# A change to a kernel

A Trainium2 kernel in raw Bass. Each change is traced through the code before it is run; then its result is given, and at the end why.

## The inputs

From the reference program:

~~~python
kernel_name = 'mk_adj_resnorm_d1_adj_r2_fb7ef5'
~~~

The reference program's inputs, by name, type and shape:

~~~text
x: float32 [128, 128, 384]
adj: float32 [128, 128, 128]
L0_gnn_Wl: float32 [2, 384, 384]
L0_gnn_bl: float32 [2, 384]
L0_gnn_Ws: float32 [2, 384, 384]
L0_gnn_bs: float32 [2, 384]
L0_gnn_Wr: float32 [2, 384, 384]
L0_gnn_br: float32 [2, 384]
L0_gnn_ln_w: float32 [2, 384]
L0_gnn_ln_b: float32 [2, 384]
~~~

## The kernel

This version passes the check below. Parts that the changes do not touch are left out, as marked.

~~~python
from contextlib import ExitStack
import concourse.bass as bass
from concourse import mybir
F32 = mybir.dt.float32
F32R = mybir.dt.float32r
ALU = mybir.AluOpType
ACT = mybir.ActivationFunctionType
AX = mybir.AxisListType
P = 128
B = 32
UP, LOW, SELF = range(3)
HI, LO = range(2)
TERMS = [(HI, HI), (LO, HI), (HI, LO)]
NEGMAX, EXPSUM, ADJSUM, DENOM, DIAG, COLS = range(6)
ATTN_EPS = 1e-10
GNN_EPS = 1e-12
OUT_EPS = 1e-5
MOST = 3.4e38
def graph_block(nc: bass.Bass, xT: bass.AP, x: bass.AP, adj: bass.AP, WT: bass.AP, bias: bass.AP,
                gain_cols: bass.AP, shift_cols: bass.AP, gain_row: bass.AP, shift_row: bass.AP, out: bass.AP):
    G, N, D = x.shape
    C = D // P
    assert N == P and D == C * P and G % 4 == 0 and G >= 16
    SCALE = float(D) ** -0.5
    FIRST, LAST = 8, G - 4
    UNROLL = 4
    END = G + 5
    with ExitStack() as ctx:
        def sb(name, shape, dtype=F32):
            return ctx.enter_context(nc.sbuf_tensor(name, shape, dtype))
# ... lines 31 to 34 left out
        w_raw = sb("w_raw", [P, 2, 3, C, D])
        w = sb("w", [P, 2, 3, 2, C, D], F32R)
        bias_all = sb("bias_all", [P, 2, 3, D])
        gain1 = sb("gain1", [P, C])
        shift1 = sb("shift1", [P, C])
        gain2 = sb("gain2", [P, D])
        shift2 = sb("shift2", [P, D])
        ident = sb("ident", [P, P])
        ident_r = sb("ident_r", [P, P], F32R)
        sides = sb("sides", [P, 2, P])
        neg_half = sb("neg_half", [P, 1])
        xt_raw = sb("xt_raw", [P, 2, C, N])
        xn = sb("xn", [P, 2, D])
        adj_tile = [sb("adj_layer1", [P, 2, N]), sb("adj_layer2", [P, 2, N])]
        hT = [sb("hT_layer1", [P, 2, 2, C, N], F32R), sb("hT_layer2", [P, 2, 2, C, N], F32R)]
        cross = [sb(f"cross{k}", [P, N], F32R) for k in (1, 2)]
        U = [sb(f"scores{k}", [P, N]) for k in (1, 2)]
        A = [sb(f"attn{k}", [P, N]) for k in (1, 2)]
        diag_scratch = [sb(f"diag_scratch{k}", [P, N]) for k in (1, 2)]
        AT = [sb(f"attnT{k}", [P, 2, N]) for k in (1, 2)]
        AT_split = [sb(f"attnT_split{k}", [P, 2, 2, N], F32R) for k in (1, 2)]
        A_blocks = sb("attn_blocks", [P, 2, 2, N])
        AT_whole = sb("attnT_whole", [P, 2, N])
        rows_blocks = sb("rows_blocks", [P, D])
        rowsT = sb("rowsT", [P, C, N])
        proj = [sb(f"proj{k}", [P, 3, D]) for k in (1, 2)]
        proj_split = [sb(f"proj_split{k}", [P, 2, 2, D], F32R) for k in (1, 2)]
        gathered = sb("gathered", [P, D])
        normed = sb("normed", [P, D])
        stats6 = sb("stats6", [P, 3, 6])
        rows = [sb(f"rows{k}", [P, 2, COLS]) for k in (1, 2)]
        y = sb("y", [P, D])
        moments = sb("moments", [P, 3, 2])
        neg_mean = sb("neg_mean", [P, 3])
        eps_units = [sb(f"eps_units{k}", [P, 2]) for k in (1, 2)]
        veps = sb("veps", [P, 3])
        rstd = sb("rstd", [P, 3])
        nbias = sb("nbias", [P, 3])
        o = sb("o", [P, 2, D])
        p_proj = bank("p_proj", [P, 3, 512])
        p_gather = [bank("p_gather1", [P, 512]), bank("p_gather2", [P, 512])]
        p_score = [bank("p_score1", [P, 4, N]), bank("p_score2", [P, 4, N])]
        E = [p_score[0][:, 2, :], p_score[1][:, 2, :]]
        p_rows = bank("p_rows", [P, 4, N])
        p_attnT = p_rows[:, 3, :]
# ... lines 80 to 86 stand in the diff
        s_const = sem("s_const")
        s_xt = [sem("s_xt_even"), sem("s_xt_odd")]
        s_xn = [sem("s_xn_even"), sem("s_xn_odd")]
        s_adj = [[sem("s_adj1_even"), sem("s_adj1_odd")], [sem("s_adj2_even"), sem("s_adj2_odd")]]
        s_out = [sem("s_out_even"), sem("s_out_odd")]
        s_attn_out = [sem("s_attn_out_even"), sem("s_attn_out_odd")]
        s_attn_in = [sem("s_attn_in_even"), sem("s_attn_in_odd")]
        s_rows_out = [sem("s_rows_out_even"), sem("s_rows_out_odd")]
# ... lines 95 to 103 left out
        s_lo = per_layer("s_lo")
        s_parts = per_layer("s_parts")
        s_score = per_layer("s_score")
        s_cross = per_layer("s_cross")
        s_negmax = per_layer("s_negmax")
        s_exp = per_layer("s_exp")
        s_attn = per_layer("s_attn")
        s_diag = per_layer("s_diag")
        s_denom2 = per_layer("s_denom2")
        s_attn_blocks = per_layer("s_attn_blocks")
        s_attnT = sem("s_attnT")
        s_side = per_layer("s_side")
        s_side_hi = per_layer("s_side_hi")
        s_side_lo = per_layer("s_side_lo")
# ... lines 118 to 122 left out
        s_proj_lo = per_layer("s_proj_lo")
        s_gather = per_layer("s_gather")
        s_whole = per_layer("s_whole")
        s_stats = per_layer("s_stats")
        s_moments = per_layer("s_moments")
        s_veps = per_layer("s_veps")
        s_rstd = per_layer("s_rstd")
        s_nbias = sem("s_nbias")
        s_normed = sem("s_normed")
        s_rows_blocks = sem("s_rows_blocks")
        s_normedT = sem("s_normedT")
        s_relu = sem("s_relu")
        s_scaled = sem("s_scaled")
        s_shifted = sem("s_shifted")
        s_y = sem("s_y")
# ... lines 138 to 143 left out
        def live(i, b):
            return not isinstance(i, int) or 0 <= b < G
        def done(eng, s, b):
            if not isinstance(b, int) or b >= 0:
                eng.wait_ge(s, b + 1)
        def moved(eng, pair, b, slot):
# ... lines 150 to 158 stand in the diff
            first = 0 if live(i, i + 1) and not direct(i, 0, i + 1) else 1
            last = 2 if live(i, i - 3) and not direct(i, 1, i - 3) else 1
            return first, last
        def done_apart(eng, s, b):
            count = b + 1 if isinstance(b, int) else eng.snap(b + 1)
            eng.wait_ge(s_setup, 5)
            eng.wait_ge(s, count)
        def low_projections(op, eng, k, b):
            done(eng, s_proj_hi[k], b)
            op.tensor_tensor(proj_split[k][:, LO], proj[k][:, UP:LOW + 1, :],
# ... lines 169 to 174 stand in the diff
            for i in range(FIRST):
                iteration(i, i % 2)
            with eng.Fori(FIRST, LAST - UNROLL + 1, UNROLL) as i:
                for n in range(UNROLL):
                    iteration(i + n, n % 2)
            for i in range(LAST, END):
                iteration(i, i % 2)
        def col(tile, slot, k):
            return tile[:, slot, k:k + 1]
        block = ctx.enter_context(nc.Block())
        @block.sync
        def _(sp):
            for b in (0, 1, 2):
                if b == 2:
                    done(sp, s_lo[0], 0)
                sp.dma_start(xt_raw[:, b % 2], xT[b]).then_inc(s_xt[b % 2], 16)
                if b == 0:
                    for which in range(3):
                        sp.dma_start(w_raw[:, 0, which], WT[0, :, which]).then_inc(s_w[0][which], 16)
                if b < 2:
                    sp.dma_start(adj_tile[0][:, b], adj[b]).then_inc(s_adj[0][b], 16)
                if b == 1:
                    sp.dma_start(bias_all[:, 0], bias[0].partition_broadcast(P)).then_inc(s_bias[0], 16)
                    for which in range(3):
                        sp.dma_start(w_raw[:, 1, which], WT[1, :, which]).then_inc(s_w[1][which], 16)
                    sp.dma_start(bias_all[:, 1], bias[1].partition_broadcast(P)).then_inc(s_bias[1], 16)
                    sp.dma_start(gain1[:], gain_cols).then_inc(s_const, 16)
                    sp.dma_start(shift1[:], shift_cols).then_inc(s_const, 16)
                    sp.dma_start(gain2[:], gain_row.partition_broadcast(P)).then_inc(s_const, 16)
# ... lines 204 to 216 stand in the diff
            def load_attn(i, slot):
# ... lines 218 to 231 stand in the diff
                                 blocks[s][:, first:last]).then_inc(s_attn_in[slot], 16)
# ... lines 233 to 247 stand in the diff
            sp.dma_start(adj_tile[0][:, 0], adj[2]).then_inc(s_adj[0][0], 16)
            def iteration(i, p):
                q = 1 - p
                if live(i, i + 3):
                    done(sp, s_lo[0], i + 1)
                    sp.dma_start(xt_raw[:, q], xT[i + 3]).then_inc(s_xt[q], 16)
                if live(i, i - 1):
                    done(sp, s_attn[1], i - 3)
                    sp.dma_start(adj_tile[1][:, q], adj[i - 1]).then_inc(s_adj[1][q], 16)
                if live(i, i - 1) and not direct_rows(i, i - 1):
                    store_rows(i - 1, q)
                store_attn(i, p)
                if live(i, i - 3):
# ... lines 261 to 267 stand in the diff
                    sp.dma_start(adj_tile[0][:, q], adj[i + 3]).then_inc(s_adj[0][q], 16)
                if live(i, i - 5):
                    done(sp, s_o, i - 5)
                    sp.dma_start(out[i - 5], o[:, q]).then_inc(s_out[q], 16)
            run(sp, iteration)
            moved(sp, s_out, G - 2, 0)
            moved(sp, s_out, G - 1, 1)
        @block.tensor
        def _(pe):
            def score_step(k, slot, n):
                return nc.tensor.matmul(p_score[k][:, HI:LO + 1, :], hT[k][:, slot, HI, n, :],
                                        hT[k][:, slot, HI:LO + 1, n, :], start=(n == 0), stop=(n == C - 1))
            def project_step(k, slot, which, n):
                c, (mv, st) = n // 3, TERMS[n % 3]
                return nc.tensor.matmul(p_proj[:, which, 0:D], hT[k][:, slot, st, c, :],
                                        w[:, k, which, mv, c, :], start=(n == 0), stop=(n == 8))
            def project_and_score(i, k, b, slot, other, b_other, slot_other, b_before, first, last_part,
                                  b_gather=None):
                project, score = live(i, b), live(i, b_other)
                if project:
                    before, b_last = (1 - k, b_before) if live(i, b_before) else (k, b - 1)
                    done(pe, s_biased[before], b_last)
                for n in range(18):
                    if project:
                        if isinstance(b, int) and b == 0 and n % 3 == 0:
                            pe.wait_ge(s_w_lo[k], n // 3 + 1)
                        last = project_step(k, slot, UP + n // 9, n % 9)
                    if score and n == first:
                        done(pe, s_lo[other], b_other)
                        done(pe, s_diag[other], b_other - 1)
                    if score and n >= first and (n - first) % 2 == 0 and (n - first) // 2 < C:
                        step = score_step(other, slot_other, (n - first) // 2)
                        if (n - first) // 2 == C - 1:
                            step.then_inc(s_parts[other], 1)
                    if b_gather is not None and n == 16:
                        gather(k, b_gather)
                    if score and n == last_part:
                        done(pe, s_cross[other], b_other)
                        nc.tensor.matmul(p_score[other][:, HI, :], cross[other][:], ident_r[:], start=False,
                                         stop=True, skip_group_check=True).then_inc(s_score[other], 1)
                if project:
                    last.then_inc(s_proj[k], 1)
                    if direct(i, k, b):
                        done(pe, s_attn[k], b)
                        if k == 1:
                            done(pe, s_lo[1], G - 1)
                        nc.tensor.transpose(p_attnT, A[k][:], ident[:]).then_inc(s_attnT, 1)
                    done(pe, s_self_biased[before], b_last)
                    if isinstance(b, int) and b == 0:
                        pe.wait_ge(s_w_lo[k], 3 * C)
                    for n in range(9):
                        last = project_step(k, slot, SELF, n)
                    last.then_inc(s_self[k], 1)
# ... lines 321 to 330 stand in the diff
            pe.wait_ge(s_setup, 5)
            pe.wait_ge(s_ident_r, 1)
            pe.wait_ge(s_ident_p, 2)
# ... lines 334 to 354 stand in the diff
        @block.vector
        def _(dve):
            def row_moments(k, b, slot):
                done(dve, s_self_biased[k], b)
# ... lines 359 to 368 stand in the diff
                done(dve, s_moments[k], b)
                done(dve, s_denom2[k], b)
                return nc.vector.tensor_scalar(veps[:, k:k + 1], eps_units[k][:, slot:slot + 1], GNN_EPS,
                                               moments[:, k, 1:2], ALU.mult, ALU.add)
            def normalise_layer1(i, q):
                row_moments(0, i - 1, q)
# ... lines 375 to 398 stand in the diff
                nc.vector.bn_aggr(moments[:, 2], stats6[:, 2]).then_inc(s_y_moments, 1)
                done(dve, s_y_moments, b)
                nc.vector.tensor_scalar(veps[:, 2:3], moments[:, 2, 1:2], OUT_EPS, None, ALU.add)
                nc.vector.tensor_scalar(neg_mean[:, 2:3], moments[:, 2, 0:1], -1.0, None,
                                        ALU.mult).then_inc(s_y_veps, 1)
            def low_rows(b, slot):
                done(dve, s_hi[1], b)
                nc.vector.tensor_tensor(hT[1][:, slot, LO], relu_T, hT[1][:, slot, HI].bitcast(F32),
                                        ALU.subtract).then_inc(s_lo[1], 1)
            def add_bias(k, b, sides_too):
                if isinstance(b, int) and b == 0:
                    dve.wait_ge(s_bias[k], 16)
                if sides_too:
                    done(dve, s_proj[k], b)
                    nc.vector.tensor_tensor(proj[k][:, UP:LOW + 1, :], p_proj[:, UP:LOW + 1, 0:D],
                                            bias_all[:, k, UP:LOW + 1, :], ALU.add).then_inc(s_biased[k], 1)
                else:
                    done(dve, s_self[k], b)
                    nc.vector.tensor_tensor(proj[k][:, SELF, :], p_proj[:, SELF, 0:D],
                                            bias_all[:, k, SELF, :], ALU.add).then_inc(s_self_biased[k], 1)
            def scaled_scores(k, b, slot):
                nc.vector.tensor_tensor_reduce(U[k][:], p_score[k][:, HI, :], cross[k][:].bitcast(F32), -SCALE,
                                               MOST, ALU.add, ALU.min,
                                               col(rows[k], slot, NEGMAX)).then_inc(s_negmax[k], 1)
            def mask(i, k, b, slot):
                done(dve, s_exp[k], b)
                moved(dve, s_adj[k], b, slot)
                nc.vector.tensor_tensor_reduce(A[k][:], E[k], adj_tile[k][:, slot, :], 1.0, 0.0, ALU.mult,
                                               ALU.add, col(rows[k], slot, ADJSUM)).then_inc(s_attn[k], 1)
                done(dve, s_attn[k], b)
                if not direct(i, k, b):
                    nc.vector.transpose(A_blocks[:, 1 - slot, k], A[k][:]).then_inc(s_attn_blocks[k], 1)
            def diagonal(k, b, slot):
                done(dve, s_attn[k], b)
                nc.vector.tensor_tensor_reduce(diag_scratch[k][:], A[k][:], ident_p[k], 1.0, 0.0, ALU.mult,
                                               ALU.add, col(rows[k], slot, DIAG)).then_inc(s_diag[k], 1)
            def block_rows(b):
# ... lines 436 to 442 stand in the diff
                dve.wait_ge(s_w_hi[k][which], 1)
                nc.vector.tensor_tensor(w[:, k, which, LO], w_raw[:, k, which],
                                        w[:, k, which, HI].bitcast(F32), ALU.subtract).then_inc(s_w_lo[k], C)
            dve.wait_ge(s_setup, 5)
            nc.vector.tensor_copy(ident_r[:], ident[:]).then_inc(s_ident_r, 1)
            for k in range(2):
                nc.vector.tensor_copy(ident_p[k], ident[:]).then_inc(s_ident_p, 1)
            dve.wait_ge(s_ident_p, 2)
            dve.wait_ge(s_w[0][UP], 16)
            for c in range(C):
                nc.vector.tensor_copy(w[:, 0, UP, HI, c], w_raw[:, 0, UP, c]).then_inc(s_w_hi[0][UP], 1)
                dve.wait_ge(s_w_hi[0][UP], c + 1)
                nc.vector.tensor_tensor(w[:, 0, UP, LO, c], w_raw[:, 0, UP, c],
                                        w[:, 0, UP, HI, c].bitcast(F32), ALU.subtract).then_inc(s_w_lo[0], 1)
            low_weights(0, LOW)
            done(dve, s_score[0], 0)
            scaled_scores(0, 0, 0)
            low_weights(0, SELF)
            mask(0, 0, 0, 0)
# ... lines 462 to 520 stand in the diff
            def cross_scores(k, b):
                done(act, s_parts[k], b)
                nc.scalar.activation(cross[k][:], p_score[k][:, LO, :], ACT.Copy).then_inc(s_cross[k], 1)
            def exponentials(k, b, slot):
                done(act, s_negmax[k], b)
                nc.scalar.activation(E[k], U[k][:], ACT.Exp, bias=col(rows[k], slot, NEGMAX),
                                     scale=-1.0, accum_out=col(rows[k], slot, EXPSUM)).then_inc(s_exp[k], 1)
            def high_sides(k, b):
                done(act, s_side[k], b)
                done(act, s_gather[k], b - 1)
                nc.scalar.activation(AT_split[k][:, HI], AT[k][:], ACT.Copy).then_inc(s_side_hi[k], 1)
            def high_projections(k, b):
                done(act, s_biased[k], b)
                nc.scalar.activation(proj_split[k][:, HI], proj[k][:, UP:LOW + 1, :],
                                     ACT.Copy).then_inc(s_proj_hi[k], 1)
            def normalise(which, rows_in, rows_out, s_rows):
                nc.scalar.activation(rows_out, rows_in, ACT.Identity, bias=nbias[:, which:which + 1],
                                     scale=rstd[:, which:which + 1]).then_inc(s_rows, 1)
            def relu_rows(i, b, slot):
                if isinstance(i, int) and b == 0:
                    act.wait_ge(s_const, 64)
                done(act, s_lo[1], b - 1)
                if direct_rows(i, b):
                    done(act, s_normedT, 0)
                    rows_in = relu_T
                else:
                    act.wait_ge(s_rows_in[slot], (b - slot) * 32 + 64)
                    rows_in = rowsT[:]
                for c in range(C):
# ... lines 550 to 555 stand in the diff
            def squared_denominators(k, b, slot):
                done(act, s_attn[k], b)
                nc.scalar.activation(eps_units[k][:, slot:slot + 1], col(rows[k], slot, EXPSUM), ACT.Square,
                                     bias=col(rows[k], slot, ADJSUM), scale=ATTN_EPS).then_inc(s_denom2[k], 1)
            def finish(i, q):
                moved(act, s_out, i - 7, q)
                done(act, s_y_nbias, i - 5)
                normalise(2, y[:], o[:, q, :], s_o)
            def high_input(b, slot):
                moved(act, s_xt, b, slot)
                done(act, s_self[0], b - 2)
                nc.scalar.activation(hT[0][:, slot, HI], xt_raw[:, slot], ACT.Copy).then_inc(s_hi[0], 1)
            def high_weights(k, which):
                act.wait_ge(s_w[k][which], 16)
                nc.scalar.activation(w[:, k, which, HI], w_raw[:, k, which],
                                     ACT.Copy).then_inc(s_w_hi[k][which], 1)
            high_input(0, 0)
            cross_scores(0, 0)
            high_weights(0, LOW)
            high_weights(0, SELF)
            exponentials(0, 0, 0)
            squared_denominators(0, 0, 0)
            def iteration(i, p):
                q = 1 - p
                if isinstance(i, int) and i == 0:
# ... lines 581 to 588 stand in the diff
                    done(act, s_nbias, i - 1)
# ... lines 590 to 618 stand in the diff
        def _(pool):
            def cut_sides(k, b):
                nc.gpsimd.tensor_tensor(AT[k][:], AT_whole[:, k].unsqueeze(1).broadcast_to([P, 2, N]), sides[:],
                                        ALU.mult).then_inc(s_side[k], 1)
            def low_sides(k, b):
                done(pool, s_side_hi[k], b)
                nc.gpsimd.tensor_tensor(AT_split[k][:, LO], AT[k][:], AT_split[k][:, HI].bitcast(F32),
                                        ALU.subtract).then_inc(s_side_lo[k], 1)
            def reciprocal_root(which):
                return nc.gpsimd.tensor_tensor(rstd[:, which:which + 1], veps[:, which:which + 1], neg_half[:],
                                               ALU.pow)
            def negative_bias(which):
                return nc.gpsimd.tensor_tensor(nbias[:, which:which + 1], neg_mean[:, which:which + 1],
                                               rstd[:, which:which + 1], ALU.mult)
            def deviation_layer1(b):
                done(pool, s_veps[0], b)
# ... lines 635 to 637 left out
            def deviation_layer2(b):
                done(pool, s_veps[1], b)
# ... lines 640 to 645 left out
            def low_input(b, slot):
                done(pool, s_hi[0], b)
                nc.gpsimd.tensor_tensor(hT[0][:, slot, LO], xt_raw[:, slot], hT[0][:, slot, HI].bitcast(F32),
                                        ALU.subtract).then_inc(s_lo[0], 1)
            nc.gpsimd.memset(ident[:], 0.0).then_inc(s_setup, 1)
# ... lines 651 to 653 left out
            nc.gpsimd.affine_select(out=ident[:], in_=ident[:], compare_op=ALU.not_equal, fill=1.0, base=0,
                                    pattern=[[-1, P]], channel_multiplier=1).then_inc(s_setup, 1)
            nc.gpsimd.affine_select(out=sides[:, UP, :], in_=sides[:, UP, :], compare_op=ALU.is_gt, fill=0.0,
                                    base=0, pattern=[[-1, P]], channel_multiplier=1).then_inc(s_setup, 1)
            nc.gpsimd.affine_select(out=sides[:, LOW, :], in_=sides[:, LOW, :], compare_op=ALU.is_gt,
# ... lines 659 to 662 left out
            def iteration(i, p):
                q = 1 - p
                if isinstance(i, int) and i == 0:
                    low_input(1, 1)
                if live(i, i - 4) and not by_vector(i, 1, i - 4):
                    low_projections(nc.gpsimd, pool, 1, i - 4)
                if attn_layers(i - 1)[0] < attn_layers(i - 1)[1]:
                    pool.wait_ge(s_attn_in[q], attn_moves(i - 1, q) * 4)
# ... lines 671 to 689 left out
def kernel(x, adj, L0_gnn_Wl, L0_gnn_bl, L0_gnn_Ws, L0_gnn_bs, L0_gnn_Wr, L0_gnn_br, L0_gnn_ln_w, L0_gnn_ln_b):
# ... lines 691 to 693 left out
    G, N, D = x.shape
    C = D // P
# ... lines 696 to 716 left out
~~~

## The check

Each version is built for the chip and then run in the instruction-level simulator with its race detector on. The run must end, and the outputs must be finite and agree with the reference within bounds. A version can fail by a data race, a semaphore race, a deadlock, NaN or inf, wrong values, a read of memory that it has not written, or a refusal by the build. The simulator fills memory that was never written with NaN and refuses most reads of bytes that still belong to an earlier tile.

## Change 1, to the kernel above

~~~diff
--- before.py
+++ after.py
@@ -80,7 +80,10 @@
         ident_p = [p_score[0][:, 3, :], p_score[1][:, 3, :]]
         attn_mem = [nc.dram_tensor(f"attn_mem_{slot}", (P, 2, N), F32, kind="Internal").ap() for slot in range(2)]
         rows_mem = [nc.dram_tensor(f"rows_mem_{slot}", (P, D), F32, kind="Internal").ap() for slot in range(2)]
-        ctx_rows = [gathered[:], p_gather[1][:, 0:D]]
+        def home(k, b):
+            return p_gather[0] if k == 0 or isinstance(b, int) and b == G - 1 else p_gather[1]
+        def ctx_rows(k, b):
+            return gathered[:] if k == 0 else home(k, b)[:, 0:D]
         relu_T = p_rows[:, 0:C, :]
         s_w = [[sem(f"s_w{k}_{name}") for name in ("up", "low", "self")] for k in (1, 2)]
         s_bias = [sem("s_bias1"), sem("s_bias2")]
@@ -150,9 +153,9 @@
             if not isinstance(b, int) or b >= 0:
                 eng.wait_ge(pair[slot], (b - slot) * 8 + 16)
         def attn_moves(i, slot):
-            return (i - slot) * 8 + 16
+            return (i - slot) * 8 + (16 if slot == 1 else 0)
         def direct(i, k, b):
-            return isinstance(i, int) and (b == 0 if k == 0 else G - 2 <= b < G)
+            return isinstance(i, int) and (0 <= b < 2 if k == 0 else G - 2 <= b < G)
         def direct_rows(i, b):
             return isinstance(i, int) and b == G - 1
         def attn_layers(i):
@@ -169,6 +172,8 @@
                              proj_split[k][:, HI].bitcast(F32), ALU.subtract).then_inc(s_proj_lo[k], 1)
         def last_graph(i):
             return isinstance(i, int) and i == G + 2
+        def draining(i):
+            return isinstance(i, int) and i >= G
         def by_vector(i, k, b):
             return isinstance(i, int) and (0 <= b < 2 if k == 0 else G - 2 <= b < G)
         def run(eng, iteration):
@@ -204,13 +209,10 @@
                     sp.dma_start(shift2[:], shift_row.partition_broadcast(P)).then_inc(s_const, 16)
             def store_attn(i, slot):
                 first, last = attn_layers(i)
-                blocks1, blocks2 = i + 1, i - 2
-                if not isinstance(i, int):
-                    blocks1, blocks2 = sp.snap(blocks1), sp.snap(blocks2)
                 if first == 0:
-                    sp.wait_ge(s_attn_blocks[0], blocks1)
-                if last == 2:
-                    sp.wait_ge(s_attn_blocks[1], blocks2)
+                    sp.wait_ge(s_attn_blocks[0], i)
+                elif last == 2:
+                    sp.wait_ge(s_attn_blocks[1], i - 2)
                 if first < last:
                     sp.dma_start(attn_mem[slot][:, first:last], A_blocks[:, slot, first:last]).then_inc(
                         s_attn_out[slot], 16)
@@ -218,14 +220,7 @@
                 first, last = attn_layers(i)
                 if first == last:
                     return
-                moves, cut1, cut2 = attn_moves(i, slot), i + 1, i - 3
-                if not isinstance(i, int):
-                    moves, cut1, cut2 = sp.snap(moves), sp.snap(cut1), sp.snap(cut2)
-                sp.wait_ge(s_attn_out[slot], moves)
-                if first == 0:
-                    sp.wait_ge(s_side[0], cut1)
-                if last == 2 and (not isinstance(i, int) or i >= 4):
-                    sp.wait_ge(s_side[1], cut2)
+                sp.wait_ge(s_attn_out[slot], attn_moves(i, slot))
                 blocks = attn_mem[slot].rearrange("(r a) k (s b) -> s a k r b", a=B, b=B)
                 for s in range(4):
                     sp.dma_start(AT_whole[s * B:(s + 1) * B, first:last, :].rearrange("a k (r b) -> a k r b", b=B),
@@ -233,15 +228,12 @@
             def store_rows(b, slot):
                 done(sp, s_rows_blocks, b)
                 sp.dma_start(rows_mem[slot], rows_blocks[:]).then_inc(s_rows_out[slot], 16)
-            def load_rows(b, slot):
-                moves, read = (b - slot) * 8 + 16, b
-                if not isinstance(b, int):
-                    moves, read = sp.snap(moves), sp.snap(read)
-                sp.wait_ge(s_rows_out[slot], moves)
-                if not isinstance(b, int) or b >= 1:
-                    sp.wait_ge(s_relu, read)
+            def load_rows(i, b, slot):
+                sp.wait_ge(s_rows_out[slot], (b - slot) * 8 + 16)
                 blocks = rows_mem[slot].rearrange("(r a) (c s b) -> s a c r b", a=B, b=B, c=C)
                 for s in range(4):
+                    if s == 3 and live(i, i):
+                        sp.wait_ge(s_side[0], i + 1)
                     sp.dma_start(rowsT[s * B:(s + 1) * B, :, :].rearrange("a c (r b) -> a c r b", b=B),
                                  blocks[s]).then_inc(s_rows_in[slot], 16)
             done(sp, s_diag[0], 0)
@@ -261,7 +253,9 @@
                     done(sp, s_y, i - 5)
                     sp.dma_start(xn[:, q], x[i - 3]).then_inc(s_xn[q], 16)
                 if live(i, i - 1) and not direct_rows(i, i - 1):
-                    load_rows(i - 1, q)
+                    load_rows(i, i - 1, q)
+                if draining(i):
+                    done(sp, s_side[1], i - 4)
                 load_attn(i, p)
                 if live(i, i + 3):
                     done(sp, s_attn[0], i + 1)
@@ -321,10 +315,15 @@
             def gather(k, b):
                 done(pe, s_side_lo[k], b)
                 done(pe, s_proj_lo[k], b)
-                done(pe, s_whole[0] if k == 0 else s_y, b - 1)
+                if k == 0:
+                    done(pe, s_whole[0], b - 1)
+                elif isinstance(b, int) and b == G - 1:
+                    done(pe, s_whole[0], b)
+                else:
+                    done(pe, s_y, b - 1)
                 for side in (UP, LOW):
                     for n, (mv, st) in enumerate(TERMS):
-                        last = nc.tensor.matmul(p_gather[k][:, 0:D], AT_split[k][:, st, side, :],
+                        last = nc.tensor.matmul(home(k, b)[:, 0:D], AT_split[k][:, st, side, :],
                                                 proj_split[k][:, mv, side, :],
                                                 start=(side == UP and n == 0), stop=(side == LOW and n == 2))
                 last.then_inc(s_gather[k], 1)
@@ -334,21 +333,28 @@
             project_and_score(-1, 1, -4, 1, 0, 0, 0, -1, 0, 14)
             def iteration(i, p):
                 q = 1 - p
-                if last_graph(i):
-                    project_and_score(i, 1, i - 3, q, 1, G, 0, i, 0, 14, i - 4)
+                if isinstance(i, int) and i == 0:
+                    project_and_score(0, 0, 0, 0, 0, G, 0, -4, 0, 14)
+                    project_and_score(0, 1, -3, 1, 0, 1, 1, 0, 0, 14)
+                    gather(0, 0)
                     return
-                late = isinstance(i, int) and (i == 0 or i >= G)
-                first, last_part = (10, 17) if late else (0, 14)
-                project_and_score(i, 0, i, p, 0, i + 1, q, i - 4, first, last_part)
+                if draining(i):
+                    if last_graph(i):
+                        project_and_score(i, 1, i - 3, q, 1, G, 0, i, 0, 14, i - 4)
+                        return
+                    project_and_score(i, 1, i - 3, q, 1, i - 2, p, i, 10, 17)
+                    if live(i, i - 1):
+                        done(pe, s_normed, i - 1)
+                        done(pe, s_lo[1], i - 2)
+                        for c in range(C):
+                            last = nc.tensor.transpose(relu_T[:, c, :], normed[:, c * P:(c + 1) * P], ident[:])
+                        last.then_inc(s_normedT, 1)
+                    gather(1, i - 4)
+                    return
+                project_and_score(i, 0, i, p, 0, i + 1, q, i - 4, 0, 14)
                 if live(i, i - 4):
                     gather(1, i - 4)
-                project_and_score(i, 1, i - 3, q, 1, i - 2, p, i, first, last_part)
-                if live(i, i - 1) and direct_rows(i, i - 1):
-                    done(pe, s_normed, i - 1)
-                    done(pe, s_lo[1], i - 2)
-                    for c in range(C):
-                        last = nc.tensor.transpose(relu_T[:, c, :], normed[:, c * P:(c + 1) * P], ident[:])
-                    last.then_inc(s_normedT, 1)
+                project_and_score(i, 1, i - 3, q, 1, i - 2, p, i, 0, 14)
                 if live(i, i):
                     gather(0, i)
             run(pe, iteration)
@@ -359,10 +365,10 @@
                 done(dve, s_diag[k], b)
                 done(dve, s_gather[k], b)
                 nc.vector.scalar_tensor_tensor(
-                    out=ctx_rows[k], in0=proj[k][:, SELF, :], scalar=col(rows[k], slot, DIAG),
-                    in1=p_gather[k][:, 0:D], op0=ALU.mult, op1=ALU.add).then_inc(s_whole[k], 1)
+                    out=ctx_rows(k, b), in0=proj[k][:, SELF, :], scalar=col(rows[k], slot, DIAG),
+                    in1=home(k, b)[:, 0:D], op0=ALU.mult, op1=ALU.add).then_inc(s_whole[k], 1)
                 done(dve, s_whole[k], b)
-                nc.vector.bn_stats(stats6[:, k], ctx_rows[k]).then_inc(s_stats[k], 1)
+                nc.vector.bn_stats(stats6[:, k], ctx_rows(k, b)).then_inc(s_stats[k], 1)
                 done_apart(dve, s_stats[k], b)
                 nc.vector.bn_aggr(moments[:, k], stats6[:, k]).then_inc(s_moments[k], 1)
             def row_variance(k, b, slot):
@@ -375,24 +381,25 @@
                 row_variance(0, i - 1, q)
                 nc.vector.tensor_scalar(neg_mean[:, 0:1], moments[:, 0, 0:1], -1.0, None,
                                         ALU.mult).then_inc(s_veps[0], 1)
-            def centre_layer2(i):
+            def centre_layer2(i, b):
                 if isinstance(i, int) and i == 4:
                     dve.wait_ge(s_const, 64)
-                nc.vector.scalar_tensor_tensor(out=ctx_rows[1], in0=ctx_rows[1], scalar=moments[:, 1, 0:1],
+                nc.vector.scalar_tensor_tensor(out=ctx_rows(1, b), in0=ctx_rows(1, b), scalar=moments[:, 1, 0:1],
                                                in1=gain2[:], op0=ALU.subtract,
                                                op1=ALU.mult).then_inc(s_scaled, 1)
             def output_rows(i, p):
                 b = i - 4
                 done(dve, s_rstd[1], b)
                 done(dve, s_scaled, b)
-                nc.vector.scalar_tensor_tensor(out=ctx_rows[1], in0=ctx_rows[1], scalar=rstd[:, 1:2],
+                nc.vector.scalar_tensor_tensor(out=ctx_rows(1, b), in0=ctx_rows(1, b), scalar=rstd[:, 1:2],
                                                in1=shift2[:], op0=ALU.mult, op1=ALU.add).then_inc(s_shifted, 1)
                 done(dve, s_shifted, b)
                 moved(dve, s_xn, b, p)
                 done(dve, s_o, b - 1)
-                nc.vector.scalar_tensor_tensor(out=y[:], in0=ctx_rows[1], scalar=0.0,
+                nc.vector.scalar_tensor_tensor(out=y[:], in0=ctx_rows(1, b), scalar=0.0,
                                                in1=xn[:, p, :], op0=ALU.max,
                                                op1=ALU.add).then_inc(s_y, 1)
+            def output_moments(b):
                 done(dve, s_y, b)
                 nc.vector.bn_stats(stats6[:, 2], y[:]).then_inc(s_y_stats, 1)
                 done_apart(dve, s_y_stats, b)
@@ -436,7 +443,7 @@
                 done(dve, s_normed, b)
                 nc.vector.transpose(rows_blocks[:], normed[:]).then_inc(s_rows_blocks, 1)
             def cut_sides(k, b):
-                done(dve, s_attnT, 0 if k == 0 else b - G + 3)
+                done(dve, s_attnT, b if k == 0 else b - G + 4)
                 nc.vector.tensor_tensor(AT[k][:], p_attnT.unsqueeze(1).broadcast_to([P, 2, N]), sides[:],
                                         ALU.mult).then_inc(s_side[k], 1)
             def low_weights(k, which):
@@ -462,59 +469,86 @@
             diagonal(0, 0, 0)
             def iteration(i, p):
                 q = 1 - p
+                if draining(i):
+                    drain(i, p, q)
+                    return
                 if live(i, i - 1):
                     normalise_layer1(i, q)
                 if live(i, i - 2):
                     low_rows(i - 2, p)
                 if live(i, i - 3):
                     mask(i, 1, i - 3, q)
+                if isinstance(i, int) and i == 0:
+                    add_bias(0, 0, True)
+                    cut_sides(0, 0)
+                    add_bias(0, 0, False)
+                    low_projections(nc.vector, dve, 0, 0)
                 if live(i, i + 1):
                     done(dve, s_score[0], i + 1)
                 if live(i, i - 3):
                     diagonal(1, i - 3, q)
                 if live(i, i + 1):
                     scaled_scores(0, i + 1, q)
-                if live(i, i):
+                if not isinstance(i, int) or i > 0:
                     add_bias(0, i, True)
-                if live(i, i) and direct(i, 0, i):
-                    cut_sides(0, i)
-                if live(i, i - 1) and not direct_rows(i, i - 1):
+                if isinstance(i, int) and i == 1:
+                    cut_sides(0, 1)
+                if live(i, i - 1):
                     block_rows(i - 1)
                 if live(i, i + 1):
                     mask(i, 0, i + 1, q)
                     diagonal(0, i + 1, q)
-                if live(i, i):
+                if not isinstance(i, int) or i > 0:
                     add_bias(0, i, False)
-                if by_vector(i, 0, i):
-                    low_projections(nc.vector, dve, 0, i)
                 if isinstance(i, int) and i == 1:
-                    low_weights(1, LOW)
-                if last_graph(i):
-                    add_bias(1, i - 3, True)
-                    cut_sides(1, i - 3)
+                    low_projections(nc.vector, dve, 0, 1)
                 if live(i, i - 4):
                     row_moments(1, i - 4, p)
-                if last_graph(i):
+                    row_variance(1, i - 4, p).then_inc(s_veps[1], 1)
+                    centre_layer2(i, i - 4)
+                    output_rows(i, p)
+                if live(i, i - 2):
+                    done(dve, s_score[1], i - 2)
+                if live(i, i - 3):
+                    add_bias(1, i - 3, True)
+                if live(i, i - 2):
+                    scaled_scores(1, i - 2, p)
+                if live(i, i - 4):
+                    output_moments(i - 4)
+                if live(i, i - 3):
+                    add_bias(1, i - 3, False)
+                if isinstance(i, int) and i in (1, 2):
+                    for which in (UP, LOW) if i == 1 else (SELF,):
+                        low_weights(1, which)
+            def drain(i, p, q):
+                if live(i, i - 1):
+                    normalise_layer1(i, q)
+                if live(i, i - 2):
+                    low_rows(i - 2, p)
+                if i == G:
+                    mask(i, 1, i - 3, q)
+                    diagonal(1, i - 3, q)
+                if live(i, i - 3):
+                    done(dve, s_proj_lo[1], i - 4)
+                    add_bias(1, i - 3, True)
+                    if direct(i, 1, i - 3):
+                        cut_sides(1, i - 3)
+                if live(i, i - 2):
+                    done(dve, s_score[1], i - 2)
+                    scaled_scores(1, i - 2, p)
+                    mask(i, 1, i - 2, p)
+                    diagonal(1, i - 2, p)
+                if by_vector(i, 1, i - 3):
                     low_projections(nc.vector, dve, 1, i - 3)
+                if live(i, i - 4):
+                    row_moments(1, i - 4, p)
+                if live(i, i - 3):
                     add_bias(1, i - 3, False)
                 if live(i, i - 4):
                     row_variance(1, i - 4, p).then_inc(s_veps[1], 1)
-                    centre_layer2(i)
+                    centre_layer2(i, i - 4)
                     output_rows(i, p)
-                if live(i, i - 2):
-                    done(dve, s_score[1], i - 2)
-                if live(i, i - 3) and not last_graph(i):
-                    add_bias(1, i - 3, True)
-                if live(i, i - 2):
-                    scaled_scores(1, i - 2, p)
-                if live(i, i - 3) and not last_graph(i):
-                    if direct(i, 1, i - 3):
-                        cut_sides(1, i - 3)
-                    add_bias(1, i - 3, False)
-                    if by_vector(i, 1, i - 3):
-                        low_projections(nc.vector, dve, 1, i - 3)
-                if isinstance(i, int) and i < 2:
-                    low_weights(1, UP if i == 0 else SELF)
+                    output_moments(i - 4)
             run(dve, iteration)
         @block.scalar
         def _(act):
@@ -550,6 +584,7 @@
                     last = nc.scalar.activation(relu_T[:, c, :], rows_in[:, c, :], ACT.Relu,
                                                 bias=shift1[:, c:c + 1], scale=gain1[:, c:c + 1])
                 last.then_inc(s_relu, 1)
+            def high_rows(b, slot):
                 done(act, s_relu, b)
                 done(act, s_self[1], b - 2)
                 nc.scalar.activation(hT[1][:, slot, HI], relu_T, ACT.Copy).then_inc(s_hi[1], 1)
@@ -581,8 +616,10 @@
                     high_input(1, 1)
                 if live(i, i - 2):
                     relu_rows(i, i - 2, p)
-                if live(i, i + 1):
+                if live(i, i + 1) and not (isinstance(i, int) and i == 0):
                     cross_scores(0, i + 1)
+                if live(i, i - 2):
+                    high_rows(i - 2, p)
                 if live(i, i - 4):
                     high_sides(1, i - 4)
                 if live(i, i - 1):
@@ -590,29 +627,39 @@
                     if not direct_rows(i, i - 1):
                         done(act, s_rows_blocks, i - 2)
                     normalise(0, gathered[:], normed[:], s_normed)
+                if isinstance(i, int) and i == 0:
+                    high_sides(0, 0)
+                    high_projections(0, 0)
+                    cross_scores(0, 1)
                 if live(i, i + 1):
                     exponentials(0, i + 1, q)
-                if live(i, i):
+                if live(i, i) and not (isinstance(i, int) and i == 0):
                     high_sides(0, i)
                     high_projections(0, i)
                 if live(i, i + 2):
                     high_input(i + 2, p)
                 if live(i, i + 1):
                     squared_denominators(0, i + 1, q)
-                if live(i, i - 3):
+                if live(i, i - 3) and (not draining(i) or i == G):
                     squared_denominators(1, i - 3, q)
-                if live(i, i - 5):
+                if live(i, i - 5) and not draining(i):
                     finish(i, q)
                 if live(i, i - 2):
                     cross_scores(1, i - 2)
                 if live(i, i - 3):
+                    if draining(i):
+                        done(act, s_gather[1], i - 4)
                     high_projections(1, i - 3)
                 if live(i, i - 2):
                     exponentials(1, i - 2, p)
-                if isinstance(i, int) and i == 0:
+                if draining(i) and live(i, i - 2):
+                    squared_denominators(1, i - 2, p)
+                if live(i, i - 5) and draining(i):
+                    finish(i, q)
+                if isinstance(i, int) and i == 1:
                     high_weights(1, UP)
                     high_weights(1, LOW)
-                if isinstance(i, int) and i == 1:
+                if isinstance(i, int) and i == 2:
                     high_weights(1, SELF)
             run(act, iteration)
         @block.gpsimd
~~~

### Trace

1. The diff in order.
 - `ctx_rows` becomes a function, and `home(1, G-1)` is `p_gather[0]`.
 - `attn_moves` loses 16 for slot 0, and `direct` for layer 1 (k=0) now covers b=0 and 1.
 - `draining(i)` is new: `i >= G`.
 - `store_attn` and `load_attn` drop waits. `load_rows` drops the `s_relu` wait and gains `s_side[0]`. SP gains `done(sp, s_side[1], i - 4)`.
 - PE `gather` gets new waits, and the PE iteration is split into i=0, draining and main.
 - DVE gets `drain`, a moved `output_moments`, moved weights and a new `cut_sides` count.
 - ACT gets `high_rows`, reordered i=0 work, earlier squares and a later `finish` when draining, and a `s_gather[1]` wait.

2. Does the attention move count fit?
 - At i=0, b=1 is direct and i-3 is not live, so `attn_layers(0)` is (1, 1): no move.
 - Slot 1 first moves at i=1 with count 8*0+16 = 16. Slot 0 first moves at i=2 with count 16.
 - At i=G, slot 0 has had G/2 stores, 8G in all, equal to `attn_moves(G, 0)`.
 - Pool's wait `attn_moves(1, 1) * 4` is 64, which is four loads of 16. The counts agree.

3. Does `s_attn_blocks[0] >= i` cover both layers?
 - The first layer-one transpose is b=2 at i=1, so iteration i brings the count to i.
 - The `elif` skips layer two's wait, but `mask(i, 1, i - 3, q)` precedes `mask(i, 0, i + 1, q)` on DVE, whose queue the Trainium skill (PSUM page) calls strict FIFO. The later increment therefore covers the earlier transpose.
 - At i=G, first is 1 and last is 2, so the wait is G-2. `drain(G)` masks G-3, raising the count to G-2. Closed.

4. Is `rowsT` overwritten before `relu_rows(i-2)` has read it, now that the `s_relu` wait is gone?
 - `store_rows(i-1)` waits `s_rows_blocks`. `block_rows(i-1)` waits `s_normed(i-1)`, which ACT raises after `relu_rows(i-2)` in the same iteration.
 - DVE has also passed `low_rows(i-2)`, which waits `s_hi[1]`. Closed by `done(dve, s_normed, b)`.

5. Is `AT_whole` overwritten before its readers finish?
 - Layer one: `sp.wait_ge(s_side[0], i + 1)` before the fourth rows load covers cut b=i.
 - Layer two: pool's order is left out, but ACT runs `high_sides(1, i - 4)`, which waits `s_side[1]`, before `normalise(0, ...)`. `s_normed(i-1)` thus implies that cut, and SP waits for it through `s_rows_blocks`.
 - At i=G the rows path is skipped, and the new `s_side[1]` wait asks for G-3, reachable from cut G-4. Closed for that trip.

6. Start-up, i=0.
 - PE projects (0,0), transposes after `s_attn[0] >= 1`, projects SELF after `s_w_lo[0] >= 3C`, scores b=1, then gathers.
 - DVE runs `add_bias`, `cut_sides(0,0)` (`s_attnT >= 1`), the SELF bias and the low projection. ACT runs `high_sides`, `high_projections`, `cross_scores(0,1)`. No cycle appears.
 - At i=1, `cut_sides(0,1)` needs `s_attnT >= 2`, and its transpose waits for mask b=1, which follows the first cut. The first write of `relu_T`, at i=2, needs the rows load that waited `s_side[0] >= 2`, so the shared bank is ordered.
 - The layer-two weights, split at i=1 and 2, are wanted at i=3.

7. Drain, i=G, traced for a cycle.
 - DVE's `done(dve, s_proj_lo[1], G-4)` is met by pool. `add_bias(1, G-3, True)` follows PE's UP and LOW projections.
 - `mask(G, 1, G-2)` needs ACT's exponentials, behind `done(act, s_gather[1], G-4)`. PE reaches that gather after the normed transposes, which need `s_normed(G-1)` and `s_lo[1] >= G-1`, both raised before the contested points. No cycle.
 - A[1] holds G-2 until PE's transpose at G+1. `cut_sides(1, G-2)` precedes `mask(G+1, 1, G-1)`, so the overwrite is ordered.
 - `s_attnT` reaches 3 and then 4; the cuts ask for b-G+4+1 = 3 and 4. Agreed.

8. The `p_gather[0]` reuse.
 - `gather(1, G-1)` waits `s_whole[0] >= G`, raised after layer one's last read of that bank. `ctx_rows(1, G-1)` then stays in that bank, while G-2 keeps `p_gather[1]`. Operands match the earlier kind: one PSUM tensor input. Closed.

9. Last trips of PE.
 - `run` uses `range(LAST, END)` with `END = G + 5`, so the last i is G+4.
 - i=G+2 takes `last_graph`, gathers G-2 inside the projection and returns. i=G+3 gathers G-1.
 - At i=G+4, `draining` is true, `last_graph` false, and `project_and_score` with b=G+1 and b_other=G+2 does nothing. Does a guard then stop `gather(1, i - 4)`, which the old code put under `if live(i, i - 4)`?
 - None is printed: the call is unconditional in the draining branch. `gather(1, G)` begins with `done(pe, s_side_lo[1], G)`, which waits for G+1. The other engines' printed layer-two work is guarded by `live` to b at most G-1, so one increment per graph gives G. Not met.

10. Last trip of SP.
 - `if draining(i): done(sp, s_side[1], i - 4)` at i=G+4 calls `wait_ge(s_side[1], G + 1)`.
 - `s_side[1]` rises once per `cut_sides(1, b)`: b up to G-3 by pool, G-2 and G-1 by DVE under `live` and `direct`. The total is G.
 - `done` tests only `b >= 0`, so it does not suppress b=G. SP stops before `out[G-1]` is stored.

11. Could hidden pool lines supply the missing increment? They are left out and unchanged, and the old kernel needed only G. Nothing printed creates a graph G.

12. Weighing. The removed waits close through other chains, and the bank reuse is ordered. Two waits at i=G+4, one on PE and one on SP, exceed by one what their semaphores can reach, on every schedule. The forecast is a hang at the end of the drain.

Verdict before the run: it deadlocks (chance of passing: 4 in 100).

### Result

The version failed with a data race.

~~~text
RaceCondition: Single-core race (core 0)
READ(rows2) without proper synchronization with prior op WRITE(rows2) which is DVE instruction #4564, but this READ is only synchronized with DVE instructions through #4563.
Prior Instruction I-3152 : DVE TENSOR_TENSOR_REDUCE wait:S[s_attn2]>=127 out=[dt.float32@diag_scratch2_set:[[128, 128], [1, 128]], dt.float32@rows2_set+4:[[10, 128], [1, 1]]] in=[dt.float32@attn2_set:[[128, 128], [1, 128]], dt.float32@p_score2_set+384:[[512, 128], [1, 128]], 0, 1] isa_opcode=174 verify=True op_name=TENSOR_TENSOR_REDUCE rd1_en=True subdim=0 shape=CustomDveShape.TTSS imm2=0.0 row=2 perf_max=0 stateful=False 
Current Instruction I-3156 : DVE TensorScalarPtr wait:S[s_gather2]>=125 out=[dt.float32@p_gather2_set:[[512, 128], [1, 384]]] in=[dt.float32@proj2_set+768:[[1152, 128], [1, 384]], dt.float32@rows2_set+4:[[10, 128], [1, 1]], dt.float32@p_gather2_set:[[512, 128], [1, 384]]] op0=AluOpType.mult reverse0=False op1=AluOpType.add reverse1=False apply_transpose=False is_tensor_scalar_addr=False is_scalar_tensor_tensor=True is_tensor_tensor_scan=False negate_second_output=False  update:S[s_whole2]++1
~~~

## Trying a fix

The prior write waits `s_attn2` >= 127, so it is `diagonal` for graph 126; the current read waits `s_gather2` >= 125, so it is `row_moments` for graph 124. Both use slot 0 of `rows2`, column DIAG. The new `drain` line `diagonal(1, i - 2, p)` precedes `row_moments(1, i - 4, p)`, destroying a live value; a wait alone would keep the wrong one. The write must follow the read. ACT's early square likewise overwrites `eps_units[1]` before `row_variance` reads it and needs `s_veps[1]`. Moving `cut_sides(1, G-2)` before `row_moments` also lost the gather that protected `AT[1]` from pool's `low_sides(1, G-3)`, likely later in pool's left-out order. Steps 9 and 10 hold: two waits at G+4 need `live` guards.

~~~diff
--- before.py
+++ after.py
@@ -255,5 +255,5 @@
                 if live(i, i - 1) and not direct_rows(i, i - 1):
                     load_rows(i, i - 1, q)
-                if draining(i):
+                if draining(i) and live(i, i - 4):
                     done(sp, s_side[1], i - 4)
                 load_attn(i, p)
@@ -350,5 +350,6 @@
                             last = nc.tensor.transpose(relu_T[:, c, :], normed[:, c * P:(c + 1) * P], ident[:])
                         last.then_inc(s_normedT, 1)
-                    gather(1, i - 4)
+                    if live(i, i - 4):
+                        gather(1, i - 4)
                     return
                 project_and_score(i, 0, i, p, 0, i + 1, q, i - 4, 0, 14)
@@ -533,4 +534,5 @@
                     add_bias(1, i - 3, True)
                     if direct(i, 1, i - 3):
+                        done(dve, s_side_lo[1], i - 4)
                         cut_sides(1, i - 3)
                 if live(i, i - 2):
@@ -538,9 +540,10 @@
                     scaled_scores(1, i - 2, p)
                     mask(i, 1, i - 2, p)
-                    diagonal(1, i - 2, p)
                 if by_vector(i, 1, i - 3):
                     low_projections(nc.vector, dve, 1, i - 3)
                 if live(i, i - 4):
                     row_moments(1, i - 4, p)
+                if live(i, i - 2):
+                    diagonal(1, i - 2, p)
                 if live(i, i - 3):
                     add_bias(1, i - 3, False)
@@ -654,4 +657,5 @@
                     exponentials(1, i - 2, p)
                 if draining(i) and live(i, i - 2):
+                    done(act, s_veps[1], i - 4)
                     squared_denominators(1, i - 2, p)
                 if live(i, i - 5) and draining(i):
~~~

Graph i-4's DIAG and `eps_units[1]` values are now read before graph i-2 replaces them, and the guards remove the waits for a graph G. PE asks for the moved diagonal only on the next trip. ACT's new wait comes before `finish`, while `row_variance` comes before `output_rows`, so neither waits in a ring. The wait on `s_side_lo[1]` depends on left-out pool order, though the gather needs it anyway. Another hidden drain race is the main risk. Chance of passing: 82 in 100.

The patched version passed the check.

The run confirms that the five hunks together pass the check; none was run alone, and the patched version was not run on a chip. The patch cures the fault. It gives up some overlap: the diagonal now waits behind the gather, and ACT's square behind `row_variance`. At G+2 the `s_side_lo[1]` wait repeats an order that PE's gather already gives. "overwrites `eps_units[1]` before" is too strong: those accesses were unordered.

## Why change 1 failed

The rule comes from the message (the read must be synchronised with the latest write) and from the code (the slot is reused too early). Before the change, the layer-two diagonal ahead of that read was `diagonal(1, i - 3, q)`, in the other slot.

A chip is exposed too: by the code's order the old value is overwritten, so the earlier graph can get the later graph's diagonal (not run). The Trainium skill's Vector engine page says that a per-partition statistic read by the next Vector op with no semaphore is read stale, so which of the two values arrives is not assured.

The trace in hindsight. Step 7 missed it. It followed the drain at i=G for a cycle and checked `A[1]` for overwriting, never the slots of `rows` and `eps_units`. It also left `AT[1]` unchecked: a race between `cut_sides(1, G-2)` and pool's `low_sides(1, G-3)` is likely, but no run showed it.

Steps 9 and 10 stand on the code. The waits for G + 1 come at i=G+4, and the run stopped in the trip i=G. The patched version guards both with `live(i, i - 4)`, and its run ends. Step 12 ranked the hang first because no earlier fault had been found.

To carry over. When a drain path moves a later graph's work ahead of an earlier graph's reads, list every slotted buffer that work writes, small per-row statistics included, and compare the slots of both graphs. A wait on the earlier graph's count does not protect a slot that the later graph has already overwritten.
